# A change to a kernel

A Trainium2 kernel in raw Bass. Each change is traced through the code before it is run; then its result is given, and at the end why.

## The inputs

From the reference program:

~~~python
kernel_name = 'mk_xattn_ffn_d1_seqx_r2_444e0b'
~~~

The reference program's inputs, by name, type and shape:

~~~text
x: float32 [4, 2048, 512]
ctx_512: float32 [4, 77, 256]
L0_xattn_Wq: float32 [512, 512]
L0_xattn_bq: float32 [512]
L0_xattn_Wk: float32 [256, 512]
L0_xattn_bk: float32 [512]
L0_xattn_Wv: float32 [256, 512]
L0_xattn_bv: float32 [512]
L0_xattn_Wo: float32 [512, 512]
L0_xattn_bo: float32 [512]
L0_ffn_gate_w: float32 [8, 512]
L0_ffn_expert_w: float32 [8, 512, 512]
~~~

## The kernel

This version passes the check below. Parts that the changes do not touch are left out, as marked.

~~~python
from contextlib import ExitStack
import concourse.bass as bass
from concourse import mybir
F32, F32R, F16, BF16, I32 = (mybir.dt.float32, mybir.dt.float32r, mybir.dt.float16,
                             mybir.dt.bfloat16, mybir.dt.int32)
ALU = mybir.AluOpType
ACT = mybir.ActivationFunctionType
X = mybir.AxisListType.X
P = 128
B, LQ, DM = 4, 2048, 512
LK, DC = 77, 256
H = 16
DK = DM // H
E = 8
EPS = 1e-5
KT = DM // P
CT = DC // P
HG = P // DK
TPC = 4
CH = TPC * P
NCHUNK = B * LQ // CH
CPB = NCHUNK // B
NC = 3
PK = -(-HG * LK // NC)
KC = HG * LK
KCP = NC * PK
VC = DK + 1
NTOK = B * LQ
REGION = NTOK + P
ROW = DM + 3
C_RSTD, C_NMR, C_ID = DM, DM + 1, DM + 2
NTILE = NTOK // P + E
UNROLL = 8
SCALE = 1.0 / float(DK) ** 0.5
TOP = 16384.0
STEPS = ([("T", t) for t in range(TPC)] + [("C", t) for t in range(TPC)] + [("NM",), ("S", 0), ("Q", 0)])
for _g in range(1, KT):
    STEPS += [("S", _g), ("O", _g - 1), ("Q", _g), ("PV", _g - 1)] + [("M", _g - 1, t) for t in range(TPC)]
STEPS += [("O", KT - 1), ("GC",), ("PV", KT - 1)] + [("M", KT - 1, t) for t in range(TPC)] + [("GX",), ("R",)]
FRONT, CORE, TAIL = {"T", "Q", "M", "GX"}, {"NM", "S", "PV"}, {"C", "O", "GC", "R"}
BANKED = {"T", "C", "NM", "Q", "M", "O", "GX", "GC", "R"}
SPLIT = {"T", "C", "Q"}
WB = 3
LAST = NCHUNK + 1
def steps_of(front, core, tail):
    return [s for s in STEPS if (s[0] in FRONT and front) or (s[0] in CORE and core) or (s[0] in TAIL and tail)]
class Chunk:
    def __init__(self, b, c):
        self.b, self.c = b, c
    def plus(self, k):
        return Chunk(self.b, self.c + k)
    @property
    def static(self):
        return isinstance(self.b, int)
    @property
    def n(self):
        return self.b * CPB + self.c
    @property
    def slot(self):
        return self.c % CPB
    @property
    def batch(self):
        return self.b + self.c // CPB
    def is_(self, k):
        return self.static and self.n == k
    def steps(self):
        i = self.n if self.static else 1
        return steps_of(i < NCHUNK - 1, 0 <= i < NCHUNK, i >= 1)
    def number(self, what, kinds):
        own = [s for s in self.steps() if s[0] in kinds]
        first, second, full = (len([s for s in steps_of(*p) if s[0] in kinds])
                               for p in ((True, False, False), (True, True, False), (True, True, True)))
        k = own.index(what)
        if self.is_(-1):
            return k
        if self.is_(0):
            return first + k
        if self.is_(NCHUNK):
            before = len([s for s in steps_of(False, True, True) if s[0] in kinds])
            return first + second + full * (NCHUNK - 2) + before + k
        return (self.n - 1) * full + (first + second + k)
def build(nc, x, ctx, Wq, bq, Wk, bk, Wv, bv, Wo, bo, gate_w, expert_w, out):
    es = ExitStack()
    sems = {}
    def sb(name, shape, dt=F32, stack=es):
        return stack.enter_context(nc.sbuf_tensor(name, shape, dt))
    def sem(name):
        if name not in sems:
            sems[name] = es.enter_context(nc.semaphore(name))
        return sems[name]
    def wait_alone(eng, name, value):
        eng.wait_ge(sem(name), value)
        eng.sem_inc(sem("waited_alone"))
    def steps(eng, name):
        n = [0]
        def do(ins):
            n[0] += 1
            ins.then_inc(sem(name), 1)
            eng.wait_ge(sem(name), n[0])
        return do
    rows = nc.dram_tensor("rows_by_expert", [E * REGION + P, ROW], F32)
    rows = rows.ap()
    out_rows = out.rearrange("b s d -> (b s) d")
    ident = sb("ident", [P, P])
    base = sb("base", [P, E])
    inv = sb("inv", [P, 8])
    scl = sb("scl", [P, 8])
    S_WQ, S_WO, S_G, S_V, S_WG, S_E = range(6)
    attention = ExitStack()
    def sa(name, shape, dt=F32):
        return sb(name, shape, dt, attention)
    wq = [sa(f"wq_{s}", [P, KT, DM], F16) for s in ("hi", "lo")]
    wo = [sa(f"wo_{s}", [P, KT, DM], F16) for s in ("hi", "lo")]
    gt = [sa(f"gate_{s}", [P, KT, E], F16) for s in ("hi", "lo")]
    wg = [sa(f"wogate_{s}", [P, KT, E], F16) for s in ("hi", "lo")]
    k_all = [sa(f"k_all_{s}", [P, B, KT, LK], F32R) for s in ("hi", "lo")]
    k_cur = [sa(f"k_cur_{s}", [P, KT, KCP], F32R) for s in ("hi", "lo")]
    v_all = [sa(f"v_all_{s}", [PK, B, KT, NC, 2 * VC], F16) for s in ("hi", "lo")]
    mask_k = sa("mask_k", [P, HG])
    sel = sa("sel", [P, KT, KCP], F32R)
    tri = sa("tri", [P, P], BF16)
    ones = sa("ones", [P, P], BF16)
    bo_rep = sa("bo_rep", [P, DM])
    bq_s = sa("bq_s", [P, KT])
    gate_c = sa("gate_c", [P, E])
    exp_scale = sa("exp_scale", [P, 1])
    inv_y = sa("inv_y", [P, 1])
    inv_gc = sa("inv_gc", [P, 1])
    pows = sa("pows", [P, 2, TPC])
    weight8 = sa("weight8", [P, E])
    token = sa("token", [P, TPC])
    xt = sa("xt", [P, CPB, TPC, DM])
    xv = x.rearrange("b (c t p) d -> (b c) p t d", t=TPC, p=P)
    with ExitStack() as st:
        def sp_(name, shape, dt=F32):
            return sb(name, shape, dt, st)
        wraw = {n: sp_("raw_" + n, [P, KT, DM]) for n in ("q", "o")}
        craw = {n: sp_("raw_" + n, [P, CT, DM]) for n in ("k", "v")}
        cx = sp_("cx", [LK, B, DC])
        cxT = sp_("cxT", [P, CT, B, KCP])
        bvec = sp_("bvec", [P, 3, KT])
        bv_rep = sp_("bv_rep", [P, DM])
        g8 = sp_("g8", [E, DM])
        gmean = sp_("gmean", [E, 1])
        gc8 = sp_("gc8", [E, DM])
        gT = sp_("gT", [P, KT, E])
        woT = sp_("woT", [P, KT, DM])
        wgf = sp_("wgf", [P, KT, E])
        kT = sp_("kT", [P, B, KT, LK])
        vf = sp_("vf", [PK, B, NC, DM])
        vs = [sp_(f"vs_{s}", [PK, B, NC, DM], F16) for s in ("hi", "lo")]
        mask_v = sp_("mask_v", [PK, NC, 2])
        self32 = sp_("sel32", [P, KT, KCP])
        bo_mat = sp_("bo_mat", [P, KT, P])
        mx = sp_("mx", [P, 8])
        onesf = sp_("onesf", [P, P])
        bank = [st.enter_context(nc.psum_tensor(f"prep{i}", [P, 512], F32)) for i in range(4)]
        blk = st.enter_context(nc.Block())
        @blk.sync
        def _(sp):
            def load(dst, src, name, n=1):
                sp.dma_start(dst, src).then_inc(sem(name), 16)
            load(cx[:], ctx.rearrange("b s d -> s b d"), "ld_cx")
            load(craw["k"][:], Wk.rearrange("(t p) n -> p t n", p=P), "ld_wk")
            load(craw["v"][:], Wv.rearrange("(t p) n -> p t n", p=P), "ld_wv")
            load(wraw["o"][:], Wo.rearrange("(t p) n -> p t n", p=P), "ld_wo")
            load(wraw["q"][:], Wq.rearrange("(t p) n -> p t n", p=P), "ld_wq")
            for c in range(CPB):
                load(xt[:, c, :, :], xv[c], f"x_in{c}")
        @blk.scalar
        def _(act):
            with nc.allow_non_contiguous_dma(reason="a few bias vectors by feature"):
                for n, v in enumerate((bq, bk, bo)):
                    act.dma_start(bvec[:, n, :], v.rearrange("(t p) -> p t", p=P)).then_inc(sem("ld_bias"), 16)
            act.dma_start(g8[:], gate_w).then_inc(sem("ld_bias"), 16)
            act.dma_start(bv_rep[:], bv.rearrange("(a n) -> a n", a=1).to_broadcast([P, DM])).then_inc(sem("ld_bias"), 16)
            act.dma_start(bo_rep[:], bo.rearrange("(a n) -> a n", a=1).to_broadcast([P, DM])).then_inc(sem("ld_bias"), 16)
        NBIAS = 6 * 16
        @blk.gpsimd
        def _(pool):
            do = steps(pool, "pool_prep")
            do(nc.gpsimd.memset(ident[:], 0.0))
            do(nc.gpsimd.memset(onesf[:], 1.0))
            do(nc.gpsimd.affine_select(out=ident[:], in_=ident[:], compare_op=ALU.not_equal, fill=1.0, base=0,
                                       pattern=[[-1, P]], channel_multiplier=1))
            do(nc.gpsimd.affine_select(out=onesf[:], in_=onesf[:], compare_op=ALU.is_gt, fill=0.0, base=0,
                                       pattern=[[1, P]], channel_multiplier=-1))
            do(nc.gpsimd.tensor_copy(tri[:], onesf[:]))
            do(nc.gpsimd.memset(ones[:], 1.0))
            do(nc.gpsimd.memset(mask_k[:], 1.0))
            do(nc.gpsimd.affine_select(out=mask_k[:], in_=mask_k[:], compare_op=ALU.is_ge, fill=0.0, base=0,
                                       pattern=[[-DK, HG]], channel_multiplier=1))
            do(nc.gpsimd.affine_select(out=mask_k[:], in_=mask_k[:], compare_op=ALU.is_ge, fill=0.0, base=DK - 1,
                                       pattern=[[DK, HG]], channel_multiplier=-1))
            do(nc.gpsimd.memset(mask_v[:], 1.0))
            do(nc.gpsimd.affine_select(out=mask_v[:], in_=mask_v[:], compare_op=ALU.is_ge, fill=0.0, base=0,
                                       pattern=[[PK - LK, NC], [-LK, 2]], channel_multiplier=1))
            do(nc.gpsimd.affine_select(out=mask_v[:], in_=mask_v[:], compare_op=ALU.is_ge, fill=0.0, base=LK - 1,
                                       pattern=[[LK - PK, NC], [LK, 2]], channel_multiplier=-1))
            do(nc.gpsimd.memset(self32[:], 0.0))
            do(nc.gpsimd.affine_select(out=self32[:, :, 0:KC].rearrange("p g (j s) -> p g j s", j=HG),
                                       in_=self32[:, :, 0:KC].rearrange("p g (j s) -> p g j s", j=HG),
                                       compare_op=ALU.not_equal, fill=1.0, base=0,
                                       pattern=[[-HG, KT], [-1, HG], [0, LK]], channel_multiplier=1))
            nc.gpsimd.memset(pows[:, 0, :], -0.5)
            nc.gpsimd.memset(pows[:, 1, :], 0.5)
            do(nc.gpsimd.iota(base[:], pattern=[[REGION, E]], base=0, channel_multiplier=0,
                              allow_small_or_imprecise_dtypes=True))
            do(nc.gpsimd.iota(weight8[:], pattern=[[-1, E]], base=E, channel_multiplier=0,
                              allow_small_or_imprecise_dtypes=True))
            do(nc.gpsimd.iota(token[:], pattern=[[P, TPC]], base=0, channel_multiplier=1,
                              allow_small_or_imprecise_dtypes=True))
            nc.gpsimd.memset(cxT[:, :, :, KC:KCP], 0.0).then_inc(sem("consts"), 1)
            for n, (c0, c1) in enumerate(((S_WQ, S_G + 1), (S_V, S_WG + 1))):
                pool.wait_ge(sem("mx_in"), n + 1)
                nc.gpsimd.partition_all_reduce(mx[:, c0:c1], mx[:, c0:c1], P, bass.bass_isa.ReduceOp.max)\
                    .then_inc(sem("mx_out"), 1)
        uses = [("cx", b, k) for b in range(B) for k in range(CT)]
        uses += [("g", 0, 0)] + [("k", g, 0) for g in range(KT)] + [("v", b, c) for b in range(B) for c in range(NC)]
        uses += [("wo", k, 0) for k in range(KT)] + [("wg", 0, 0)]
        @blk.tensor
        def _(pe):
            pe.wait_ge(sem("consts"), 1)
            for n, (kind, a, c) in enumerate(uses):
                if n >= 4:
                    pe.wait_ge(sem("prep_used"), n - 3)
                ps = bank[n % 4]
                if kind == "cx":
                    pe.wait_ge(sem("ld_cx"), 16)
                    last = nc.tensor.transpose(ps[:, 0:LK], cx[:, a, c * P:(c + 1) * P], ident[0:LK, 0:LK])
                elif kind == "k":
                    pe.wait_ge(sem("ld_wk"), 16)
                    pe.wait_ge(sem("prep_used"), uses.index(("cx", B - 1, CT - 1)) + 1)
                    for k in range(CT):
                        last = nc.tensor.matmul(ps[:, 0:B * LK], craw["k"][:, k, a * P:(a + 1) * P],
                                                cxT[:, k, :, 0:LK], start=k == 0, stop=k == CT - 1)
                elif kind == "v":
                    pe.wait_ge(sem("ld_wv"), 16)
                    for k in range(CT):
# ... lines 240 to 265 left out
            def split(dst, src, s):
                do(nc.vector.tensor_scalar(dst[0], src, s, None, ALU.mult))
                nc.vector.scalar_tensor_tensor(out=dst[1], in0=src, scalar=s, in1=dst[0], op0=ALU.mult,
                                               op1=ALU.subtract)
            def scales(c0, c1):
                do(nc.vector.tensor_scalar(mx[:, c0:c1], mx[:, c0:c1], 1e-25, None, ALU.max))
                do(nc.vector.tensor_scalar(inv[:, c0:c1].bitcast(I32), mx[:, c0:c1].bitcast(I32), 0x7F800000, None,
                                           ALU.bitwise_and))
                do(nc.vector.tensor_scalar(inv[:, c0:c1], inv[:, c0:c1], 1.0 / TOP, None, ALU.mult))
                do(nc.vector.reciprocal(scl[:, c0:c1], inv[:, c0:c1]))
# ... lines 276 to 340 left out
    with ExitStack() as st:
        def sp_(name, shape, dt=F32):
            return sb(name, shape, dt, st)
# ... lines 344 to 352 left out
        negmax = sp_("negmax", [P, TPC, P])
# ... lines 354 to 369 left out
        sbank = [st.enter_context(nc.psum_tensor(f"scoresT{c}", [P, 512], F32)) for c in range(NC)]
        obank = [st.enter_context(nc.psum_tensor(f"pv{c}", [P, 512], F32)) for c in range(2)]
        wbank = [st.enter_context(nc.psum_tensor(f"work{c}", [P, 512], F32)) for c in range(WB)]
# ... lines 373 to 375 left out
        def use(i, *what):
            return i.number(what, BANKED)
        def bank_of(i, *what):
            j = i if i.static else Chunk(0, 1)
            return wbank[j.number(what, BANKED) % WB]
        def iterations(eng, iteration):
            iteration(Chunk(0, -1))
            iteration(Chunk(0, 0))
            with eng.Fori(0, B - 1) as b:
                for c in range(CPB):
                    iteration(Chunk(b, c + 1))
            for c in range(CPB):
                iteration(Chunk(B - 1, c + 1))
        def has_ln(i):
            return not i.static or i.n + 2 < NCHUNK
        class OwnCount:
            def __init__(self, per):
                self.per, self.before, self.done = per, 0, 0
            def begin(self, i):
                if not i.static:
                    if i.c == 1:
                        self.before += self.done
                    else:
                        assert self.done == self.per, self.done
                    self.base = (i.n - 1) * self.per + self.before
                else:
                    self.before += self.done + (self.per * (CPB * (B - 1) - 1) if i.n == NCHUNK - 3 else 0)
                    self.base = self.before
                self.done = 0
            def value(self):
                return self.base + self.done
        @blk.sync
        def _(sp):
            with sp.Fori(0, B - 1) as b:
                for c in range(CPB):
                    m = Chunk(b, c)
                    sp.wait_ge(sem("work_used"), use(m.plus(1), "O", TPC - 1) + 1)
                    sp.dma_start(xt[:, m.slot, :, :],
                                 xv[bass.ds(m.plus(CPB).n, 1), :, :, :].rearrange("a p t d -> p (a t) d"))\
                        .then_inc(sem(f"x_in{c}"), 16)
# ... lines 416 to 418 left out
            def do(ins):
                own.done += 1
                ins.then_inc(sem("pool_step"), 1)
                wait_alone(pool, "pool_step", own.value())
            def ln(n):
                wait_alone(pool, "ln_stats", n.n + 1)
                nc.gpsimd.tensor_tensor(std[:, n.slot % 2, :], ve[:], pows[:, 1, :], ALU.pow)
                do(nc.gpsimd.tensor_tensor(rstd[:], ve[:], pows[:, 0, :], ALU.pow))
                do(nc.gpsimd.tensor_tensor(nmr[:], mv[:, :, 0], rstd[:], ALU.mult))
                if not n.is_(0):
                    wait_alone(pool, "work_filled", use(n.plus(-2), "T", TPC - 1) + 1)
                for t in range(TPC):
                    nc.gpsimd.tensor_scalar(xn[:, t, :], xt[:, n.slot, t, :], rstd[:, t:t + 1], nmr[:, t:t + 1],
                                            ALU.mult, ALU.subtract).then_inc(sem("xn_ready"), 1)
# ... lines 433 to 463 left out
        def _(pe):
            HL = ((0, 0), (1, 0), (0, 1))
            def product(dst, a, bm, first=True, final=True):
                for n, (ia, ib) in enumerate(HL):
                    ins = nc.tensor.matmul(dst, a[ia], bm[ib], start=first and n == 0, stop=final and n == 2)
                return ins
            def used(i, *what):
                pe.wait_ge(sem("work_used"), use(i, *what) + 1)
            def transposed(ps, src):
                for k in range(KT):
                    ins = nc.tensor.transpose(ps[:, k * P:(k + 1) * P], src[:, k * P:(k + 1) * P], ident[:])
                return ins
            def scores(i, g):
                if g == 0:
                    used(i, "NM")
                for c in range(NC):
                    pe.wait_ge(sem("exp_done"), NC * (KT * i.n + g) + c + 1)
                    cols = slice(c * PK, (c + 1) * PK)
                    product(sbank[c][0:PK, :], [k[:, g, cols] for k in k_cur], [v[:, g, :] for v in q], True, False)
                    nc.tensor.matmul(sbank[c][0:PK, :], sel[:, g, cols], nmT[:], start=False, stop=True)\
                        .then_inc(sem("scores_ready"), 1)
            def values(i, g):
                G = KT * i.n + g
# ... lines 487 to 499 left out
            def banked(i, kind, *at):
                k = use(i, kind, *at)
                if not (i.is_(-1) and k < WB):
                    pe.wait_ge(sem("work_used"), k - WB + 1)
# ... lines 504 to 518 left out
                if kind == "M":
# ... lines 520 to 523 left out
                    return nc.tensor.matmul(ps[:, 0:KC], q[0][:, g, t * P:(t + 1) * P], k_cur[0][:, g, 0:KC],
                                            start=True, stop=True)
                if kind == "NM":
                    used(i.plus(-1), "M", KT - 1, TPC - 1)
                    for t in range(TPC):
                        ins = nc.tensor.transpose(ps[:, t * P:(t + 1) * P], negmax[:, t, :], ident[:])
                    return ins
                if kind in ("GX", "GC"):
                    a, w = (xnT, gt) if kind == "GX" else (cT, wg)
                    for t in range(TPC):
                        for k in range(KT):
# ... lines 535 to 545 left out
                for t in range(TPC):
                    for s_ in range(t + 1):
                        nc.tensor.matmul(ps[:, t * E:(t + 1) * E], tri[:] if s_ == t else ones[:], oh[:, s_, :],
                                         start=s_ == 0, stop=s_ == t)
                for s_ in range(TPC):
# ... lines 551 to 553 left out
            def iteration(i):
                for kind, *at in i.steps():
                    if kind == "S":
                        scores(i, *at)
                    elif kind == "PV":
                        values(i, *at)
                    else:
                        banked(i, kind, *at).then_inc(sem("work_filled"), 1)
            iterations(pe, iteration)
        @blk.scalar
        def _(act):
            act.nop().then_inc(sem("exp_done"), NC)
            def iteration(i):
                for kind, *at in i.steps():
                    if kind in SPLIT:
                        act.wait_ge(sem("work_filled"), use(i, kind, *at) + 1)
                        ps = bank_of(i, kind, *at)
                        if kind == "Q":
                            ins = nc.scalar.activation(q[0][:, at[0], :], ps[:, :], ACT.Identity,
                                                       bias=bq_s[:, at[0]:at[0] + 1])
                        else:
                            dst = (xnT if kind == "T" else cT)[0][:, :, at[0] * P:(at[0] + 1) * P]
                            ins = nc.scalar.activation(dst, ps[:, :].rearrange("p (k n) -> p k n", k=KT), ACT.Copy)
                        ins.then_inc(sem("hi_ready"), 1)
                    elif kind == "S":
                        g, = at
                        G = KT * i.n + g
# ... lines 581 to 589 left out
        def _(dve):
            own = OwnCount(21)
            def mark(ins):
                own.done += 1
                ins.then_inc(sem("dve_step"), 1)
            def do(ins):
                mark(ins)
                dve.wait_ge(sem("dve_step"), own.value())
# ... lines 598 to 602 left out
            def build_k(b, g):
                for s_ in (0, 1):
                    src = k_all[s_][:, bass.ds(b, 1), g, :].bitcast(F32).rearrange("p a s -> p (a s)")\
                        .unsqueeze(1).to_broadcast([P, HG, LK])
                    ins = nc.vector.tensor_tensor(
                        k_cur[s_][:, g, 0:KC].rearrange("p (j s) -> p j s", j=HG), src,
                        mask_k[:].unsqueeze(2).to_broadcast([P, HG, LK]), ALU.mult)
                ins.then_inc(sem("k_built"), 1)
            def ln_stats(n, t):
                if t == 0:
                    dve.wait_ge(sem(f"x_in{n.slot}"), 16 * (n.batch + 1))
                ins = nc.vector.bn_stats(bst[:, t, :], xt[:, n.slot, t, :])
                if t == TPC - 1:
                    mark(ins)
            def ln_end(n):
                wait_alone(dve, "dve_step", own.value())
                if not n.is_(0):
                    wait_alone(dve, "xn_ready", TPC * n.n)
                for t in range(TPC):
                    ins = nc.vector.bn_aggr(mv[:, t, :], bst[:, t, :])
                do(ins)
                nc.vector.tensor_scalar(ve[:], mv[:, :, 1], EPS, None, ALU.add).then_inc(sem("ln_stats"), 1)
            def ln(n):
                for t in range(TPC):
                    ln_stats(n, t)
                ln_end(n)
            def lo(i, kind, at):
                dve.wait_ge(sem("hi_ready"), i.number((kind, at), SPLIT) + 1)
                ps = bank_of(i, kind, at)
                if kind == "Q":
                    ins = nc.vector.scalar_tensor_tensor(out=q[1][:, at, :], in0=ps[:, :], scalar=bq_s[:, at:at + 1],
                                                         in1=q[0][:, at, :].bitcast(F32), op0=ALU.add,
                                                         op1=ALU.subtract)
                else:
                    dst = [v[:, :, at * P:(at + 1) * P] for v in (xnT if kind == "T" else cT)]
                    ins = nc.vector.tensor_tensor(dst[1], ps[:, :].rearrange("p (k n) -> p k n", k=KT), dst[0],
                                                  ALU.subtract)
                ins.then_inc(sem("work_used"), 1)
            def p_lo(i, g):
                for k in range(NC):
                    dve.wait_ge(sem("exp_done"), NC * (KT * i.n + g) + k + 1 + NC)
                    nc.vector.tensor_tensor(pp[1][:, g % 2, k, :], pf[:, g % 2, k, :], pp[0][:, g % 2, k, :],
                                            ALU.subtract).then_inc(sem("p_lo_ready"), 1)
            def normalise(i, g):
                for h in range(2):
                    dve.wait_ge(sem("values_ready"), 2 * (KT * i.n + g) + h + 1 + 4)
                    o = obank[h][:, 0:2 * HG * VC].rearrange("p (t j k) -> p t j k", t=2, j=HG)
                    do(nc.vector.reciprocal(den[:, h, :, :], o[:, :, :, DK]))
                    nc.vector.tensor_tensor(
                        cc[:, 2 * h:2 * h + 2, g * P:(g + 1) * P].rearrange("p t (j k) -> p t j k", j=HG),
                        o[:, :, :, 0:DK], den[:, h, :, :].unsqueeze(3).to_broadcast([P, 2, HG, DK]), ALU.mult)\
                        .then_inc(sem("normalised"), 1)
            def by_tile(ps):
                return ps[:, 0:TPC * E].rearrange("p (t e) -> p t e", t=TPC)
            def banked(i, kind, *at):
                dve.wait_ge(sem("work_filled"), use(i, kind, *at) + 1)
                ps = bank_of(i, kind, *at)
                if kind == "M":
                    g, t = at
                    return nc.vector.tensor_reduce(negmax[:, t, g * HG:(g + 1) * HG],
                                                   ps[:, 0:KC].rearrange("p (j s) -> p j s", j=HG), X, ALU.max,
                                                   negate=True)
                if kind == "NM":
                    return nc.vector.tensor_copy(nmT[:], ps[:, :])
                if kind == "GX":
                    par = i.plus(1).slot % 2
                    do(nc.vector.tensor_tensor(gx[:, par], by_tile(ps), std[:, par, :].unsqueeze(2)
# ... lines 670 to 675 left out
                if kind == "O":
# ... lines 677 to 680 left out
                    return nc.vector.scalar_tensor_tensor(out=pay[:, par, t, 0:DM], in0=ps[:, :], scalar=inv_y[:],
                                                          in1=xt[:, m.slot, t, :], op0=ALU.mult, op1=ALU.add)
                if kind == "GC":
                    return nc.vector.scalar_tensor_tensor(out=lg[:], in0=by_tile(ps), scalar=inv_gc[:], in1=gx[:, par],
                                                          op0=ALU.mult, op1=ALU.add)
# ... lines 686 to 688 left out
            def one_hot(i):
                dve.wait_ge(sem("work_used"), use(i, "GC") + 1)
                do(nc.vector.tensor_reduce(lmax[:], lg[:], X, ALU.max))
                do(nc.vector.tensor_tensor(lg[:], lg[:], lmax[:].unsqueeze(2).to_broadcast([P, TPC, E]), ALU.is_ge))
# ... lines 693 to 701 left out
            def slots(i):
                par = i.plus(-1).slot % 2
                dve.wait_ge(sem("work_used"), use(i, "R") + 1)
                do(nc.vector.tensor_tensor(lg[:], lg[:], oh[:], ALU.mult))
                do(nc.vector.tensor_reduce(slotf[:], lg[:], X, ALU.add))
                nc.vector.tensor_copy(slot[:, par, :], slotf[:])
                do(nc.vector.tensor_copy(pay[:, par, :, C_ID].bitcast(I32), token[:]))
                nc.vector.tensor_scalar(token[:], token[:], float(CH), None, ALU.add).then_inc(sem("slot_ready"), 1)
            def iteration(i):
# ... lines 711 to 715 left out
                for kind, *at in i.steps():
# ... lines 717 to 725 left out
                    elif kind == "S":
                        p_lo(i, *at)
                        if i.slot == CPB - 1 and not i.is_(NCHUNK - 1):
                            build_k(i.plus(1).batch, *at)
                    elif kind == "PV":
                        normalise(i, *at)
                    else:
                        banked(i, kind, *at).then_inc(sem("work_used"), 1)
                        if kind == "O":
                            dve.wait_ge(sem("work_used"), use(i, "O", *at) + 1)
                            mark_last = nc.vector.bn_stats(bst2[:, at[0], :], pay[:, i.plus(-1).slot % 2, at[0], 0:DM])
                            if at[0] == TPC - 1:
                                mark(mark_last)
                        if kind == "GC":
                            one_hot(i)
                        if kind == "R":
# ... lines 742 to 746 left out
    with ExitStack() as st:
        def sp_(name, shape, dt=F32):
            return sb(name, shape, dt, st)
# ... lines 750 to 761 left out
        which = sp_("which", [P, NTILE])
# ... lines 763 to 765 left out
        NBK = 6
        bank = [st.enter_context(nc.psum_tensor(f"ex{i}", [P, 512], F32)) for i in range(NBK)]
        blk = st.enter_context(nc.Block())
        @blk.sync
        def _(sp):
            for e in range(E):
                sp.dma_start(er[:, e, :, :], expert_w[e].rearrange("(t p) h -> p t h", p=P))\
                    .then_inc(sem(f"e_in{e}"), 16)
# ... lines 774 to 796 left out
        def _(pe):
            for n, (e, k) in enumerate(order):
                pe.wait_ge(sem(f"e_in{e}"), 16)
                if n >= NBK:
                    pe.wait_ge(sem("e_lo"), n - NBK + 1)
                for f in range(KT):
                    ins = nc.tensor.transpose(bank[n % NBK][:, f * P:(f + 1) * P], er[:, e, f, k * P:(k + 1) * P],
                                              ident[:])
                ins.then_inc(sem("e_transposed"), 1)
        @blk.scalar
        def _(act):
            act.wait_ge(sem("e_scale"), 1)
            for n, (e, k) in enumerate(order):
                act.wait_ge(sem("e_transposed"), n + 1)
                nc.scalar.activation(e_w[0][:, e, k, :], bank[n % NBK][:, :], ACT.Identity,
                                     scale=scl[:, S_E:S_E + 1]).then_inc(sem("e_hi"), 1)
# ... lines 813 to 857 left out
    with ExitStack() as st:
        def sp_(name, shape, dt=F32):
            return sb(name, shape, dt, st)
        U = UNROLL
# ... lines 862 to 865 left out
        tbank = [st.enter_context(nc.psum_tensor(f"mt{i}", [P, 512], F32)) for i in range(2)]
        obank2 = [st.enter_context(nc.psum_tensor(f"mo{i}", [P, 512], F32)) for i in range(2)]
        blk = st.enter_context(nc.Block())
        assert NTILE % U == 0
        def tiles(eng, body):
            with eng.Fori(0, NTILE // U - 1) as k:
                for u in range(U):
                    body(k * U + u, k, u)
            for u in range(U):
                body(NTILE - U + u, NTILE // U - 1, u)
        def has(t):
            return not isinstance(t, int) or t < NTILE
        @blk.sync
        def _(sp):
            def load(t, u):
                first = sp.value_load(tab[0:1, 0, bass.ds(t, 1)], min_val=0, max_val=E * REGION)
                sp.dma_start(row[:, u, :], rows[bass.ds(first, P), :]).then_inc(sem(f"row_in{u}"), 16)
            for u in range(U):
                load(u, u)
            with sp.Fori(1, NTILE // U) as k:
                for u in range(U):
                    sp.wait_ge(sem(f"out{u}"), 16 * k)
                    load(k * U + u, u)
        @blk.gpsimd
        def _(pool):
            def add(t, u):
                wait_alone(pool, "xn2_ready", t + 1)
                nc.gpsimd.tensor_tensor(row[:, u, 0:DM], row[:, u, 0:DM], xn2[:, u, :], ALU.add)\
                    .then_inc(sem("sum_ready"), 1)
            def body(t, k, u):
                if has(t + 1):
                    add(t + 1, (u + 1) % U)
                wait_alone(pool, "res_ready", t + 1 + 2)
                nc.gpsimd.indirect_dma_start(
                    out=out_rows, out_offset=bass.IndirectOffsetOnAxis(ap=row[:, u, C_ID:C_ID + 1].bitcast(I32), axis=0),
                    in_=res[:, u, :], in_offset=None, bounds_check=NTOK - 1, oob_is_err=False)\
                    .then_inc(sem(f"out{u}"), 16)
# ... lines 903 to 907 left out
        def _(pe):
            HL = ((0, 0), (1, 0), (0, 1))
            def tr(t, u):
                pe.wait_ge(sem("xn2_ready"), t + 1)
                pe.wait_ge(sem("t_used"), t + 1)
                for k in range(KT):
                    ins = nc.tensor.transpose(tbank[u % 2][:, k * P:(k + 1) * P], xn2[:, u, k * P:(k + 1) * P],
                                              ident[:])
                ins.then_inc(sem("t_filled"), 1)
            def mm(t, u):
                e = pe.value_load(tab[0:1, 1, bass.ds(t, 1)], min_val=0, max_val=E - 1)
                pe.wait_ge(sem("t_used"), t + 1 + 2)
                pe.wait_ge(sem("res_ready"), t + 1)
                for k in range(KT):
                    for n, (ia, ib) in enumerate(HL):
                        w = e_w[ib][:, bass.ds(e, 1), k, :].rearrange("p a n -> p (a n)")
                        ins = nc.tensor.matmul(obank2[u % 2][:, :], x2T[ia][:, u % 2, k, :], w,
                                               start=k == 0 and n == 0, stop=k == KT - 1 and n == 2)
                ins.then_inc(sem("o_filled"), 1)
            def body(t, k, u):
                if has(t + 1):
                    tr(t + 1, (u + 1) % U)
                mm(t, u)
# ... lines 931 to 933 left out
        def _(act):
            act.nop().then_inc(sem("o_filled"), 2)
            def body(t, k, u):
                act.wait_ge(sem("t_filled"), t + 1)
                act.wait_ge(sem("o_filled"), t + 1)
                nc.scalar.activation(x2T[0][:, u % 2, :, :], tbank[u % 2][:, :].rearrange("p (k n) -> p k n", k=KT),
                                     ACT.Copy).then_inc(sem("t_hi"), 1)
            tiles(act, body)
# ... lines 942 to 945 left out
            def norm(t, loads, u):
                dve.wait_ge(sem(f"row_in{u}"), 16 * loads)
                nc.vector.tensor_scalar(xn2[:, u, :], row[:, u, 0:DM], row[:, u, C_RSTD:C_RSTD + 1],
                                        row[:, u, C_NMR:C_NMR + 1], ALU.mult, ALU.add).then_inc(sem("xn2_ready"), 1)
            def lo(t, u):
                dve.wait_ge(sem("t_hi"), t + 1)
                nc.vector.tensor_tensor(x2T[1][:, u % 2, :, :], tbank[u % 2][:, :].rearrange("p (k n) -> p k n", k=KT),
                                        x2T[0][:, u % 2, :, :], ALU.subtract).then_inc(sem("t_used"), 1)
            def body(t, k, u):
                if has(t + 2):
                    norm(t + 2, k + (u + 2) // U + 1, (u + 2) % U)
                if has(t + 1):
                    lo(t + 1, (u + 1) % U)
                dve.wait_ge(sem("o_filled"), t + 1 + 2)
                dve.wait_ge(sem("sum_ready"), t + 1)
                nc.vector.scalar_tensor_tensor(out=res[:, u, :], in0=obank2[u % 2][:, :], scalar=inv[:, S_E:S_E + 1],
                                               in1=row[:, u, 0:DM], op0=ALU.mult, op1=ALU.add)\
                    .then_inc(sem("res_ready"), 1)
# ... lines 964 to 968 left out
_INS = ['x', 'ctx_512', 'L0_xattn_Wq', 'L0_xattn_bq', 'L0_xattn_Wk', 'L0_xattn_bk', 'L0_xattn_Wv', 'L0_xattn_bv',
        'L0_xattn_Wo', 'L0_xattn_bo', 'L0_ffn_gate_w', 'L0_ffn_expert_w']
def kernel(**inputs):
# ... lines 972 to 976 left out
    for name in _INS:
        a = _np.ascontiguousarray(inputs[name])
        arrays[f"in_{name}"] = a
        args.append(nc.dram_tensor(f"in_{name}", a.shape, mybir.dt.from_np(a.dtype), kind="ExternalInput").ap())
    args.append(nc.dram_tensor("out_0", (B, LQ, DM), F32, kind="ExternalOutput").ap())
# ... lines 982 to 985 left out
~~~

## The check

Each version is built for the chip and then run in the instruction-level simulator with its race detector on. The run must end, and the outputs must be finite and agree with the reference within bounds. A version can fail by a data race, a semaphore race, a deadlock, NaN or inf, wrong values, a read of memory that it has not written, or a refusal by the build. The simulator fills memory that was never written with NaN and refuses most reads of bytes that still belong to an earlier tile.

## Change 1, to the kernel above

~~~diff
--- before.py
+++ after.py
@@ -33,10 +33,15 @@
 UNROLL = 8
 SCALE = 1.0 / float(DK) ** 0.5
 TOP = 16384.0
-STEPS = ([("T", t) for t in range(TPC)] + [("C", t) for t in range(TPC)] + [("NM",), ("S", 0), ("Q", 0)])
-for _g in range(1, KT):
-    STEPS += [("S", _g), ("O", _g - 1), ("Q", _g), ("PV", _g - 1)] + [("M", _g - 1, t) for t in range(TPC)]
-STEPS += [("O", KT - 1), ("GC",), ("PV", KT - 1)] + [("M", KT - 1, t) for t in range(TPC)] + [("GX",), ("R",)]
+STEPS = [("C", 0), ("NM",), ("S", 0)]
+for _t in range(TPC):
+    STEPS += [("T", _t), ("O", _t)] + ([("C", _t + 1)] if _t < TPC - 1 else [("GC",)])
+for _g in range(KT):
+    STEPS += [("S", _g + 1)] if _g < KT - 1 else []
+    STEPS += [("M", _g - 1, 0)] if _g else []
+    STEPS += [("Q", _g)] + ([("M", _g - 1, 1)] if _g else [])
+    STEPS += [("PV", _g)] + ([("M", _g - 1, 2), ("M", _g - 1, 3)] if _g else [])
+STEPS += [("M", KT - 1, 0), ("M", KT - 1, 1), ("GX",), ("M", KT - 1, 2), ("M", KT - 1, 3), ("R",)]
 FRONT, CORE, TAIL = {"T", "Q", "M", "GX"}, {"NM", "S", "PV"}, {"C", "O", "GC", "R"}
 BANKED = {"T", "C", "NM", "Q", "M", "O", "GX", "GC", "R"}
 SPLIT = {"T", "C", "Q"}
~~~

### Trace

1. The diff has one hunk, the construction of `STEPS`. It alters no shape, buffer or count of steps. It moves the order in which PE, ACT and DVE walk `T, C, NM, S, Q, O, PV, M, GX, GC, R`. Touched through that order are the ring `wbank[0..2]`, `work_filled`, `work_used`, `hi_ready`, and the lifetimes of `xnT`, `cT`, `cc`, `q`, `k_cur`, `negmax`, `nmT`, `pay`, `xt`, `gx`, `lg` and `oh`.

2. New full list: C0 NM S0, T0 O0 C1, T1 O1 C2, T2 O2 C3, T3 O3 GC, S1 Q0 PV0, S2 M00 Q1 M01 PV1 M02 M03, S3 M10 Q2 M11 PV2 M12 M13, M20 Q3 M21 PV3 M22 M23, M30 M31 GX M32 M33 R. Banked kinds: T4 + C4 + NM + Q4 + M16 + O4 + GX + GC + R = 36. The old list also had 36. No step is lost or doubled: for g=0 the `M g-1` entries are skipped, and M3 is emitted in the tail.

3. Does `number` still hold? It derives every index from `steps_of`. First (i=-1) has 4+4+16+1 = 25, second (i=0) 26, full 36. Chunk 1 starts at 51, chunk 15 at 51+14·36 = 555. Chunk 15 holds C4 NM O4 GC R = 11, so chunk 16 starts at 566, which matches `first + second + full * 14 + before`. In the loop, `bank_of` uses `Chunk(0, 1)`, and 36 % 3 = 0 keeps the bank right on every trip. SPLIT gives 8, 8, 12, then 4 and 4, also consistent.

4. Is a ring bank refilled too soon? `pe.wait_ge(sem("work_used"), k - WB + 1)` demands consumption of use k-3. DVE raises `work_used` in list order, and for SPLIT kinds only after `hi_ready`, so ACT has finished too. No bank is shared by two engines at once.

5. `q` is single. Q(i,g) writes chunk i+1's query where S(i,g) reads chunk i's. New order: S1 before Q0, S2 before Q1, S3 before Q2 and Q3. ACT writes only after `work_filled` for Q(g), raised by a PE matmul issued after scores(i,g); matmuls complete in program order by the Trainium skill's TensorE page. Reads of `q` in S(i,0) follow `used(i, "NM")`, and NM itself follows `used(i.plus(-1), "M", KT - 1, TPC - 1)`, later than every Q(i-1). Both directions are ordered.

6. `k_cur`: `build_k(i.plus(1).batch, g)` follows `p_lo(i, g)`, which waits for the exponentials of scores(i,g). M(i,g), the next chunk's maximum, comes after S(g) everywhere: M00 after S2, M10 after S3, M20 and M30 later still. The M branch's own wait is in unseen lines; no old overlap with S is inverted. M(i,g) also follows Q(i,g) in each case. At i=-1 the old ring put T3 three uses before M00, not Q0, so M could never have lived on the ring wait alone.

7. `negmax` and `nmT`: M00(i) on DVE comes after DVE's NM(i) copy, which consumed the transposes. `nmT` is rewritten by NM(i+1) only after DVE passed `p_lo(i, 3)`, hence after scores(i,3). Ordered.

8. `cc`: C(i,t) transposes the result of PV(i-1,·). PV0(i) now comes after C3, and its DVE write waits on `values_ready` from matmuls issued after the C3 transposes. C0 now opens the iteration, close behind PV3(i-1). Its wait on `normalised` is in left-out lines; PV3 precedes it on PE and DVE, so such a wait has no cycle.

9. `cT`: does O(t) see C(t)? The old full order was C3 NM Q0 O0, so the ring wait of O0 was exactly C3. In the old chunk 16 the list C0 C1 C2 C3 O0 gave O0 a wait on C1, O1 on C2, O2 on C3. The old ring thus covered C(t) by itself. New order: C0 NM T0 O0 has O0 wait on C0, but C1 T1 O1 has O1 wait on O0, while C1 is only two uses back. O1 then needs an explicit `used(i, "C", 1)`. The O branch of PE's `banked` is left out. A wait on C(t) suffices; none would be a race; one on C3 would hang. The printed branches for NM and scores use explicit `used`, but that does not prove this one.

10. GC reads all of `cT`. Full order C3 T3 O3 GC makes its ring wait C3. At chunk 15, C3 O3 GC makes it O2, so coverage there comes from O3's own wait, again depending on step 9. Q0 reads all of `xnT`: T3 O3 GC Q0 gives T3, and at i=-1 (T3 Q0) it was already only T1, so an explicit T wait must exist in passing code.

11. `xnT` reuse: T0(i+1) follows GX(i) on PE, and ACT writes after its fill. Pool's xn(n) waits on `use(n.plus(-2), "T", TPC - 1)`, recomputed from the list, and T(i) needs xn(i+1), made after T3(i-1). No cycle. DVE's `ln_end(n)` waits on `TPC * n.n`, xn of the chunk before, also from the previous iteration; its exact place in `iteration` is unseen.

12. `xt` and `pay`: SP waits for `use(m.plus(1), "O", TPC - 1)` before overwriting the slot, and O3 remains the last read of chunk m. It now falls earlier, so chunk m+4 arrives sooner for its statistics. `pay[par]` at O0(i) needs the scatter of i-2 to be over; that wait is unseen, and the scatter depends on R(i-2), two iterations back. No hang follows from the moved O.

13. `gx`: GX(i) and GC(i) share parity (i+1 and i-1). GC is still before GX, so the old value is read first. `oh` and `lg`: `one_hot(i)` follows `slots(i-1)`, which waits for R(i-1); R is still last and after GC. Ordered.

14. Softmax pipeline: S0 S1 PV0 S2 PV1 S3 PV2 PV3 is the old relative order, so `pp[g % 2]`, `sbank` and `obank` alternate unchanged. Of PE and ACT steps, DVE's steps depend only on those at or before them, and of the ring uses PE waits only on earlier ones. The printed waits form no cycle. `OwnCount(21)` counts in emission order, and the kinds per iteration are unchanged.

15. Weighing: all printed dependencies survive. The riskiest new access is O1 reading `cT` two uses after C1; the ring line no longer closes it, and the line that would is an explicit C wait in the unseen O branch. Explicit waits demonstrably exist for NM and must for Q and M, which makes one for O likely. The forecast is a pass, with a race on `cT` as the main alternative and a hang on a C3 wait behind it.

Verdict before the run: it passes the check (chance of passing: 66 in 100).

### Result

The version failed with a data race.

~~~text
RaceCondition: Single-core race (core 0)
READ(negmax) without proper synchronization with prior op WRITE(negmax) which is DVE instruction #243, but this READ is only synchronized with DVE instructions through #242.
Prior Instruction I-7170 : DVE TensorReduce wait:S[work_filled]>=51 out=[dt.float32@negmax_set+396:[[512, 128], [1, 4]]] in=[dt.float32@work2_set:[[512, 128], [77, 4], [1, 77]]] op=AluOpType.max axis=AxisListType.X negate=True  update:S[work_used]++1
Current Instruction I-1581 :  PE Matmult out=[dt.float32@work1_set+384:[[512, 128], [1, 128]]] in=[dt.float32@ident_set:[[128, 128], [1, 128]], dt.float32@negmax_set+384:[[512, 128], [1, 128]]] start_tensor_calc=True stop_tensor_calc=True is_transpose=True tile_size=(128, 128) tile_position=(0, 0)  update:S[work_filled]++1
  Fi
~~~

## Trying a fix

The message sets PE's transpose of `negmax` (tile 3) against the DVE `TensorReduce` that waits for `work_filled` 51; it is cut after "Fi". That reduce is M(3, 3) of chunk 0: 25 uses at i=-1, then M(3, 3) is the 26th of 26, use 50, so `work_used` must reach 51. In the loop, NM of chunk 1 names `i.plus(-1)`, a non-static `Chunk(b, 0)`. `number` counts it as a full chunk: -36 + 51 + 34 = 49, hence a wait for 50. Chunk 0 has no R after M(3, 3). The old order had the same shortfall, but NM's ring wait was 57; `STEPS = [("C", 0), ("NM",), ("S", 0)]` moves NM to use 52, whose ring wait is 50. The wait must cover 51. Naming R gives exactly that; chunk -1 has no R and keeps M. No other printed `use` names a non-static chunk 0.

~~~diff
--- before.py
+++ after.py
@@ -530,5 +530,5 @@
                                             start=True, stop=True)
                 if kind == "NM":
-                    used(i.plus(-1), "M", KT - 1, TPC - 1)
+                    used(i.plus(-1), *(("M", KT - 1, TPC - 1) if i.is_(0) else ("R",)))
                     for t in range(TPC):
                         ins = nc.tensor.transpose(ps[:, t * P:(t + 1) * P], negmax[:, t, :], ident[:])
~~~

For b = 0 the wait becomes 51, the use of M(3, 3) in chunk 0; later it covers R, which follows M(3, 3) in DVE order. PE filled R earlier and DVE consumes it before NM, so no cycle arises. Chunk 0 keeps its exact static M wait. The remaining risk is the one from step 9: if the left-out O branch has no wait on C, O1 races on `cT`, hidden until now. A pass is somewhat likelier than not. Chance of passing: 62 in 100.

The patched version passed the check.

The run confirms that a wait for 51 closes the reported race, and no race on `cT` was reported. The patched version was not run on a chip. The patch cures the fault and keeps the whole new order. From chunk 2 on, NM waits for R as well, one use more than `negmax` needs. `number` still returns 49 for M(3, 3) of a non-static chunk 0, so any other wait that named it would be one short as well.

## Why change 1 failed

The formula for a loop chunk is exact for chunk 0 only where every step that chunk 0 leaves out stands before the one asked for; `steps()` substitutes `i = 1` for it. Before the change, NM's own place behind the T and C uses protected the read. On a chip the short wait is the same, and the Trainium skill's overview calls unsynchronised access to the same memory a real hazard. Visible damage is possible rather than certain (not run).

The trace in hindsight. Step 3 went wrong. It asked "Does `number` still hold?" and tested the list lengths and the chunks' own starting indices, which are right. It never evaluated the dynamic formula at n = 0, which `i.plus(-1)` reaches on the first loop trip. Step 5 then took `used(i.plus(-1), "M", KT - 1, TPC - 1)` at face value as placing NM behind M(3, 3), and step 7 checked the later overwrite of `negmax`, not its read.

Step 5's conclusion on `q` still holds, because even the short wait covers M(3, 2), which comes after every Q. Step 15's "all printed dependencies survive" is false, since NM's dependence on M(3, 3) did not survive on the first loop trip.

Comparing the entries after M(3, 3) in the two lists would have shown it: GX and R against GX in the old order, R against none in the new one. The flaw was thus older than the change, which removed its cover.

The leading alternative, O1 reading `cT`, named the right kind of fault, a data race, on the wrong buffer. The patched version keeps that C, T, O order and passes the check, so no such race is reported there.

To carry over. When a step list is reordered and wait values are computed from it, evaluate every cross-iteration wait at the boundary where the earlier iteration ran a shorter list than the formula assumes. Then check whether a ring wait that used to cover a short value still reaches far enough.
